# A change to a kernel

A Trainium2 kernel in raw Bass. Each change is traced through the code before it is run; then its result is given, and at the end why.

## The inputs

From the reference program:

~~~python
kernel_name = 'mk_adaln_ffn_d1_seqx_r4_8bed85'
~~~

The reference program's inputs, by name, type and shape:

~~~text
x: float32 [64, 64, 1024]
cond_128: float32 [64, 128]
fside_S_0: float32 [64]
L0_cond_weight: float32 [64, 16, 9]
L0_cond_c_weight: float32 [64, 128]
L0_ffn_gate: float32 [8, 16]
L0_ffn_kernel: float32 [1024, 1024]
L0_ffn_bias: float32 [1024]
L0_ffn_lora_A: float32 [16, 32, 1024]
L0_ffn_lora_B: float32 [16, 1024, 32]
L0_ffn_lora_A_shared: float32 [32, 1024]
L0_ffn_lora_B_shared: float32 [1024, 32]
~~~

## The kernel

This version passes the check below. Parts that the changes do not touch are left out, as marked.

~~~python
import numpy as np
import concourse.bass as bass
from concourse import mybir
from contextlib import ExitStack
F32 = mybir.dt.float32
F32R = mybir.dt.float32r
ALU = mybir.AluOpType
ACT = mybir.ActivationFunctionType
AX = mybir.AxisListType
P = 128
NS, C, L = 64, 64, 1024
D = 1024
G, CG, TAPS = 4, 16, 9
CD = 128
NL, R = 16, 32
NB = 8
SB = NS // NB
J = 8
CH, CL = 4, 4
MB = L // J + 1
HALO = TAPS // 2
KC = 8
R8, RQ = 8, R // 8
STACK = 3 * R
ROWS = STACK + 2
PAD = J - 1
WIN = 2 * J
XM = [0, 17, 33, 49, 66, 82, 98, 114, MB]
XC = len(XM) - 1
XH = 4
XSPLIT = XM[XH]
XLOAD = XSPLIT * J - HALO
FIRST = ((0, 0), (1, 0), (0, 1), (1, 1))
ORDER = ((0, 0), (0, 1), (1, 0), (1, 1))
CT = 4
# ... lines 36 to 47 stand in the diff
            return ctx.enter_context(nc.sbuf_tensor(name, shape, dt))
        def ps(name, shape):
            return ctx.enter_context(nc.psum_tensor(name, shape, F32))
        def sem(name):
            return ctx.enter_context(nc.semaphore(name))
        def early(*specs):
            with ExitStack() as own:
                return [own.enter_context(nc.sbuf_tensor(*s)) for s in specs]
        w_hi = sb("w_hi", [P, KC, D], F32R)
        w_raw, = early(("w_raw", [P, KC, D], F32))
        w_lo = sb("w_lo", [P, KC, D], F32R)
        y_hi0, y_lo0 = sb("y_hi0", [P, 2, KC, P], F32R), sb("y_lo0", [P, 2, KC, P], F32R)
        z_all, as_rep, bs_rep = early(("z_all", [C, WIN, CG, J], F32), ("as_rep", [P, L], F32),
                                      ("bs_rep", [P, R, R], F32))
        y_hi1, y_lo1 = sb("y_hi1", [P, 2, KC, P], F32R), sb("y_lo1", [P, 2, KC, P], F32R)
        _, be_raw = early(("res_front", [P, 2, D], F32), ("be_raw", [P, RQ, 512], F32))
        _, be_lo = early(("res_front2", [P, 2, D], F32), ("be_lo", [P, RQ, 512], F32R))
# ... lines 65 to 88 stand in the diff
        ident = sb("ident", [P, P])
        gmix = sb("gmix", [P, NB, R8])
        y_hi, y_lo = (y_hi0, y_hi1), (y_lo0, y_lo1)
        main = [ps(f"main{i}", [P, D]) for i in range(2)]
        conv = [ps(f"conv{i}", [P, 512]) for i in range(2)]
        spare = ps("spare", [P, 512])
        rank = ps("rank", [P, 512])
        ident_ready, halo_zero, pad_zero = sem("ident_ready"), sem("halo_zero"), sem("pad_zero")
        cw_in, cond_in, cbias_in, gate_in = sem("cw_in"), sem("cond_in"), sem("cbias_in"), sem("gate_in")
# ... lines 98 to 104 stand in the diff
        gate_cp, gate_tr, diag_done, gmix_done = sem("gate_cp"), sem("gate_tr"), sem("diag_done"), sem("gmix_done")
        bs_turned, bs_hi, bs_lo = sem("bs_turned"), sem("bs_hi"), sem("bs_lo")
        as_hi, as_lo = sem("as_hi"), sem("as_lo")
        bias_split, ones_put = sem("bias_split"), sem("ones_put")
        w_mm, w_sum, whi_done, wlo_done = sem("w_mm"), sem("w_sum"), sem("whi_done"), sem("wlo_done")
        a_mm, a_done, b_mm, b_turned = sem("a_mm"), sem("a_done"), sem("b_mm"), sem("b_turned")
        be_hid, be_lod, be_out, b_first = sem("be_hid"), sem("be_lod"), sem("be_out"), sem("b_first")
        x0_hi, x0_lo, x0_pool, y0_lo = sem("x0_hi"), sem("x0_lo"), sem("x0_pool"), sem("y0_lo")
        x_loaded, xt_done, xhi_done, xlo_done = sem("x_loaded"), sem("xt_done"), sem("xhi_done"), sem("xlo_done")
        conv_ready, conv_free = sem("conv_ready"), sem("conv_free")
        y_turned, yhi_done, ylo_done = sem("y_turned"), sem("yhi_done"), sem("ylo_done")
        ahi_done, acur_done, b_loaded = sem("ahi_done"), sem("acur_done"), sem("b_loaded")
        ax_ready, ax_half, ax_summed = sem("ax_ready"), sem("ax_half"), sem("ax_summed")
        axhi_done, axlo_done = sem("axhi_done"), sem("axlo_done")
        tile_done, main_free = sem("tile_done"), sem("main_free")
        res_in = [sem(f"res_in{g}") for g in range(G)]
        stored = [sem(f"stored{g}") for g in range(G)]
        block = ctx.enter_context(nc.Block())
        def y_part(y, h, t, mh):
# ... lines 124 to 132 stand in the diff
            return t.rearrange("p (q m h l) -> p q h m l", m=32, h=4, l=2)[:, :, :, :, jl]
        def w_bank(m):
            return (spare, rank)[m % 2][:, :]
        def a_out(q):
            return conv[q % 2][:, :].rearrange("p (b k m) -> p b k m", b=2, m=32)
# ... lines 138 to 182 stand in the diff
                                 b_scratch[part, bass.ds(b, 1), :, :].rearrange("a r d -> r a d")).then_inc(b_loaded, 16)
            def store(b, g):
                sp.wait_ge(main_free, b * G + (g + 1))
                put(b, g)
            def put(b, g):
                sp.dma_start(out_t[g, bass.ds(b * SB, SB)], res[:, g, :]).then_inc(stored[g], 16)
            sp.wait_ge(bs_hi, 1)
# ... lines 190 to 203 stand in the diff
                for oh in range(2):
                    for bq in range(2):
                        row = oh * 64 + bq * R
                        sp.dma_start(b_scratch[i, bq * 4:(bq + 1) * 4, :, oh * 512:(oh + 1) * 512].rearrange("b r d -> r b d"),
                                     part[row:row + R, :, :].bitcast(F32)).then_inc(be_out, 16)
            sp.wait_ge(b_first, 96)
# ... lines 210 to 212 left out
            def turns(b, more_x=True, more_res=True):
                sp.wait_ge(main_free, b * G + 1)
                if not (isinstance(b, int) and b == 0):
# ... lines 216 to 218 left out
                if more_x:
                    sp.wait_ge(xt_done, (b + 2) * XC)
                    load_x(b + 2)
# ... lines 222 to 229 left out
            def begin(b):
                sp.wait_ge(tile_done, b * G)
# ... lines 232 to 239 left out
            begin(NB - 2)
            turns(NB - 2, more_x=False)
            begin(NB - 1)
            turns(NB - 1, more_x=False, more_res=False)
            for h in range(2):
                sp.wait_ge(main_free, NB * G + h)
                half = slice(h * 512, (h + 1) * 512)
                sp.dma_start(out_t[G - 1, (NB - 1) * SB:NB * SB, :, half], res[:, G - 1, half]).then_inc(stored[G - 1], 16)
            for g in range(G):
                sp.wait_ge(stored[g], 16 * (NB + (g == G - 1)))
        @block.gpsimd
        def _(pool):
            nc.gpsimd.memset(ident[:, :], 0.0).then_inc(ident_ready, 1)
            pool.wait_ge(ident_ready, 1)
            nc.gpsimd.affine_select(out=ident[:, :], in_=ident[:, :], compare_op=ALU.not_equal, fill=1.0,
                                    base=0, pattern=[[-1, P]], channel_multiplier=1).then_inc(ident_ready, 1)
            nc.gpsimd.memset(ones[:, :], 1.0).then_inc(biasrep_done, 1)
            pool.wait_ge(cbias_in, 16)
            nc.gpsimd.tensor_copy(bias_rep[:, :, :, :], cbias[:, :].rearrange("a (g c) -> a g c", g=G)
                                  .unsqueeze(2).broadcast_to([1, G, J, CG])).then_inc(biasrep_done, 1)
            for half in range(2):
                if half == 1:
# ... lines 262 to 268 stand in the diff
                    for jl in range(2):
                        pool.wait_ge(as_hi, jl + 1)
                        nc.gpsimd.tensor_tensor(ordered(as_st[2 * R:STACK], jl), natural(as_rep[2 * R:STACK, :], jl),
                                                ordered(as_st[2 * R:STACK], jl).bitcast(F32), ALU.subtract).then_inc(as_lo, 1)
# ... lines 273 to 284 stand in the diff
                pool.wait_ge(yhi_done, u * CT + (i + 1))
                nc.gpsimd.tensor_tensor(y_part(y_lo, h, t, mh), y_stage[:, i % 2, :],
                                        y_part(y_hi, h, t, mh).bitcast(F32), ALU.subtract).then_inc(ylo_done, 1)
            def w_low(k):
                pool.wait_ge(whi_done, k + 1)
                nc.gpsimd.tensor_tensor(w_lo[:, k, :], w_raw[:, k, :], w_hi[:, k, :].bitcast(F32),
                                        ALU.subtract).then_inc(wlo_done, 1)
            def a_low(b):
                pool.wait_ge(ahi_done, b + 1)
                nc.gpsimd.tensor_tensor(
                    a_cur[:, :, 1, :].rearrange("p (a k) r -> p a k r", a=1),
# ... lines 296 to 319 stand in the diff
                    for i in range(CT):
                        y_low(u + 1, 1 - h, i)
                        if low and i >= 2:
                            x_low(u + 2, h, i - 2)
                if low and h == 1:
                    a_low(b + 1)
            x_low(2, 0, 0)
            x_low(2, 0, 1)
            unit(0, 1)
            with pool.Fori(1, NB - 1) as b:
                unit(b, 0)
                unit(b, 1)
            unit(NB - 1, 0, low=False)
# ... lines 333 to 353 stand in the diff
                        nc.scalar.activation(ordered(as_st[0:STACK], jl), natural(as_rep[0:STACK, :], jl),
# ... lines 355 to 369 stand in the diff
            def a_high(b):
                nc.scalar.activation(a_cur[:, :, 0, :].rearrange("p (a k) r -> p a k r", a=1),
                                     a_eff[:, bass.ds(b, 1), :, :], ACT.Copy).then_inc(ahi_done, 1)
            def ax_high(u):
                act.wait_ge(ax_ready, u + 1)
                nc.scalar.activation(ax_sum[:, :], rank[R:2 * R, 0:2 * P], ACT.Copy).then_inc(ax_half, 1)
# ... lines 376 to 406 stand in the diff
                ax_high(u)
                if low and h == 1:
                    a_high(b + 1)
                if y:
                    for i in range(CT):
                        y_high(u + 1, 1 - h, i)
                        if low and i >= 2:
                            if h == 0 and i == 2:
                                act.wait_ge(xt_done, b * XC + 2 * XC)
                            x_high(u + 2, h, i - 2)
            act.wait_ge(xt_done, 2 * XC)
# ... lines 418 to 420 left out
            with act.Fori(1, NB - 1) as b:
                unit(b, 0)
                unit(b, 1)
            unit(NB - 1, 0, low=False)
            unit(NB - 1, 1, y=False, low=False)
        @block.vector
        def _(dve):
            nc.vector.memset(w_pad[:, :, 0:PAD], 0.0).then_inc(pad_zero, 1)
            nc.vector.memset(w_pad[:, :, PAD + TAPS:], 0.0).then_inc(pad_zero, 1)
            nc.vector.memset(x_in[:, :, 0:HALO], 0.0).then_inc(halo_zero, 1)
            nc.vector.memset(x_in[:, :, HALO + L:], 0.0).then_inc(halo_zero, 1)
            dve.wait_ge(ident_ready, 2)
            nc.vector.tensor_reduce(diag[:, :], ident[:, :].rearrange("p (n r) -> p r n", r=R8), AX.X, ALU.add).then_inc(diag_done, 1)
            dve.wait_ge(pad_zero, 2)
            dve.wait_ge(cw_in, 16)
            wide = PAD + TAPS + PAD
            nc.vector.tensor_copy(z_all[:, :, :, :], bass.AP(w_pad[:, :, :].tensor, 0, [[CG * wide, C], [1, WIN], [wide, CG], [1, J]])
                                  ).then_inc(z_done, 1)
# ... lines 439 to 446 stand in the diff
                nc.vector.tensor_tensor(t_lo[:, :, w * J:(w + 1) * J, :].rearrange("p g s c -> p s g c"),
                                        main[0][:, w * 512:(w + 1) * 512].rearrange("p (s g c) -> p s g c", s=J, g=G),
                                        part.bitcast(F32), ALU.subtract).then_inc(tlo_done, 1)
# ... lines 450 to 459 stand in the diff
            def y_tile(b, h, i, order=ORDER, first=False):
                u = b * 2 + h
                t, mh = order[i]
                dve.wait_ge(conv_ready, u * CT + (i + 1))
                if not (first and i < 2):
                    dve.wait_ge(y_turned, u * CT + (i - 1))
                term = ctx_all[:, 2 * h + t, bass.ds(b * SB, SB)].unsqueeze(1).broadcast_to([P, 64, SB])
                nc.vector.tensor_tensor(y_add[:, i % 2, :].rearrange("p (m n) -> p m n", n=SB),
                                        conv[i % 2][:, :].rearrange("p (m n) -> p m n", n=SB),
                                        term, ALU.add).then_inc(conv_free, 1)
                if first and i >= 2:
                    dve.wait_ge(y0_lo, i - 1)
                elif not first and isinstance(u, int) and u == 1 and i < 2:
                    dve.wait_ge(y0_lo, i + 3)
                elif not first:
                    dve.wait_ge(ylo_done, u * CT + (i - 1 - CT))
                dve.wait_ge(conv_free, u * CT + (i + 1))
                nc.vector.transpose(y_stage[:, i % 2, :].rearrange("p (a l n c) -> p a n l c", a=2, l=2, n=SB),
                                    y_add[:, i % 2, :].rearrange("p (a m n) -> p a n m", a=2, n=SB)).then_inc(y_turned, 1)
            def y_first_low(i):
                t, mh = FIRST[i]
                dve.wait_ge(yhi_done, i + 1)
                nc.vector.tensor_tensor(y_part(y_lo, 0, t, mh), y_stage[:, i % 2, :],
# ... lines 483 to 489 stand in the diff
                dve.wait_ge(kern_in[k // 2], 64)
                dve.wait_ge(w_mm, m + 1)
                nc.vector.tensor_tensor(w_raw[:, k, half], w_bank(m), w_raw[:, k, half], ALU.add).then_inc(w_sum, 1)
            def a_turn(q):
                dve.wait_ge(a_mm, q + 1)
                nc.vector.transpose(a_eff[:, :, :, q * R8:(q + 1) * R8].rearrange("p (h b) k r -> p h k b r", h=2),
                                    a_out(q)).then_inc(a_done, 1)
            def b_turn(s):
                dve.wait_ge(b_mm, s + 1)
# ... lines 499 to 549 stand in the diff
                dve.wait_ge(axhi_done, u * 2 + 2)
                nc.vector.tensor_tensor(ax_st[2 * R:STACK, :], ax_sum[:, :],
                                        ax_st[0:R, :].bitcast(F32), ALU.subtract).then_inc(axlo_done, 1)
            def finish(b, g):
                dve.wait_ge(tile_done, b * G + (g + 1))
                dve.wait_ge(res_in[g], b * 16 + 16)
                nc.vector.tensor_tensor(res[:, g, :], main[g % 2][:, :], res[:, g, :], ALU.add).then_inc(main_free, 1)
            def unit(b, h, y=True, turn=True):
# ... lines 558 to 560 left out
                if y:
                    y_tile(nb, nh, 0)
                if turn and h == 0:
                    x_turns(b + 1, 0, 4)
                if y:
                    y_tile(nb, nh, 1)
                if turn and h == 0:
                    x_turns(b + 1, 4, XC)
                finish(b, 2 * h)
                if y:
                    y_tile(nb, nh, 2)
# ... lines 572 to 583 left out
            dve.wait_ge(res_in[G - 1], NB * 16)
            for h in range(2):
                half = slice(h * 512, (h + 1) * 512)
                dve.wait_ge(tile_done, NB * G + h)
# ... lines 588 to 590 left out
        def _(pe):
            mm = nc.tensor.matmul
# ... lines 593 to 602 left out
            nc.tensor.transpose(rank[:, NS:NS + C], cw_nat[:, :], ident[0:C, 0:C]).then_inc(cond_tr, 1)
            pe.wait_ge(cond_cp, 1)
# ... lines 605 to 611 left out
            def convolve(b, h, i, order=ORDER, first=False):
                u = b * 2 + h
                t, mh = order[i]
                if first:
                    pe.wait_ge((x0_lo, x0_pool)[t], mh + 1)
                else:
                    pe.wait_ge(xlo_done, u * 2 + (t + 1))
                if not (first and i < 2):
                    pe.wait_ge(conv_free, u * CT + (i - 1))
                n = 0
                for w in range(2):
                    rows = slice(mh * 64 + w, mh * 64 + w + 64)
                    at = J - J * w
                    for lhs, rhs in ((t_hi, x_hi), (t_hi, x_lo), (t_lo, x_hi)):
                        last = mm(conv[i % 2][:, :], lhs[:, 2 * h + t, at:at + J, :].rearrange("p s c -> p (s c)"),
                                  rhs[:, t, rows, :].rearrange("p m n -> p (m n)"), start=n == 0, stop=n == 5)
                        n += 1
                last.then_inc(conv_ready, 1)
            def merge(m):
                if m < 2:
                    pe.wait_ge(as_lo, 2)
                    pe.wait_ge(bs_lo, 1)
                    pe.wait_ge(gmix_done, 1)
                    pe.wait_ge(ctx_done, 1)
                else:
                    pe.wait_ge(w_sum, m - 1)
                mm(w_bank(m), as_st[0:STACK, m // 2, :], bs_st[0:STACK, (m % 2) * 512:(m % 2 + 1) * 512],
                   start=True, stop=True).then_inc(w_mm, 1)
            def mix_a(q):
                pe.wait_ge(la_in[q], 16)
                if q < 2:
                    pe.wait_ge(conv_free, 2 * CT)
                else:
                    pe.wait_ge(a_done, q - 1)
                for bh in range(2):
                    for jh in range(4):
                        last = mm(a_out(q)[jh * 32:(jh + 1) * 32, bh].rearrange("p k m -> p (k m)"),
                                  gmix[:, bh * 4:bh * 4 + 4, :].rearrange("p b r -> p (b r)"),
                                  la[:, q, :].rearrange("p (a m h l) -> p a l m h", a=4, m=32, h=4)[:, :, :, :, jh],
                                  start=True, stop=True)
                last.then_inc(a_mm, 1)
# ... lines 653 to 666 stand in the diff
                for lhs, rhs, first in ((yh, w_hi, True), (yh, w_lo, False), (yl, w_hi, False)):
                    for n in halves:
                        mm(main[t][:, n * 512:(n + 1) * 512], lhs, rhs[:, k, n * 512:(n + 1) * 512],
                           start=k == 0 and first, stop=False)
# ... lines 671 to 677 stand in the diff
                    lhs = a_cur[:, k, :, :].rearrange("p a r -> p (a r)")
                    for y in (y_hi, y_lo):
                        last = mm(rank[0:2 * R, 0:2 * P], lhs, y[h][:, :, k, :],
# ... lines 681 to 731 stand in the diff
                nb, nh = (b, 1) if h == 0 else (b + 1, 0)
                pe.wait_ge(ylo_done, u * CT - 2)
                pe.wait_ge(main_free, u * 2 - 1)
                for k in range(4):
                    dense(h, 0, k)
                pe.wait_ge(ylo_done, u * CT)
# ... lines 738 to 740 left out
                if y and not late:
                    convolve(nb, nh, 0)
                for k in range(4, KC):
                    dense(h, 0, k)
                if y and late:
                    pe.wait_ge(b_turned, RQ)
                    convolve(nb, nh, 0)
                pe.wait_ge(axlo_done, u + 1)
                if not (isinstance(b, int) and b == 0):
# ... lines 750 to 792 left out
~~~

## The check

Each version is built for the chip and then run in the instruction-level simulator with its race detector on. The run must end, and the outputs must be finite and agree with the reference within bounds. A version can fail by a data race, a semaphore race, a deadlock, NaN or inf, wrong values, a read of memory that it has not written, or a refusal by the build. The simulator fills memory that was never written with NaN and refuses most reads of bytes that still belong to an earlier tile.

## Change 1, to the kernel above

~~~diff
--- before.py
+++ after.py
@@ -36,12 +36,13 @@
 def adaln_ffn(nc, x, cond, cond_bias, conv_w, cond_w, gate, kern, bias,
               lora_a, lora_b, lora_as, lora_bs, out):
     b_scratch = nc.dram_tensor("b_scratch", [2, NB, R, D], F32, kind="Internal").ap()
-    x_v = x.rearrange("n (g ch cl) l -> g ch n cl l", g=G, ch=CH)
+    x_v = x.rearrange("n (g ch cl) l -> ch (n g) cl l", g=G, ch=CH)
     x_t = x.rearrange("n (g co) l -> g n co l", g=G)
     out_t = out.rearrange("n (g co) l -> g n co l", g=G)
     kern_v = kern.rearrange("(ma mm jh jl) d -> ma jh mm (jl d)", ma=4, mm=32, jh=4)
-    la_v = lora_a.rearrange("n (q r) l -> q n r l", q=RQ)
-    lb_v = lora_b.rearrange("n (oh o8 ol) r -> oh n o8 (ol r)", oh=2, o8=R8)
+    la_v = lora_a.rearrange("n (r q) l -> (n r) q l", q=RQ)
+    lb_v = lora_b.rearrange("n (o8 ol) r -> (n o8) (ol r)", o8=R8)
+    bias_v = bias.rearrange("(o8 oh ol) -> oh o8 ol", o8=R8, oh=2)
     ctx = ExitStack()
     with ctx:
         def sb(name, shape, dt=F32):
@@ -65,24 +66,24 @@
         bs_t, _, as_st, bs_st = early(("bs_t", [P, D], F32), ("res_mid", [P, D], F32),
                                       ("as_st", [P, KC, P], F32R), ("bs_st", [P, D], F32R))
         res = sb("res", [P, G, D])
-        bias_nat, bias_hi, bias_lo = early(("bias_nat", [1, D], F32), ("bias_hi", [1, D], F32R),
-                                           ("bias_lo", [1, D], F32R))
         la, = early(("la", [P, RQ, L], F32))
-        lb, = early(("lb", [P, 2, 2048], F32))
         be_hi = sb("be_hi", [P, RQ, 512], F32R)
         ax_st, ax_sum = sb("ax_st", [P, 2 * P], F32R), sb("ax_sum", [R, 2 * P])
         a_cur = sb("a_cur", [P, KC, 2, R], F32R)
         sb("front_rest", [P, D])
+        lb, = early(("lb", [P, 2, 2048], F32))
         x_in = sb("x_in", [P, CL, L + 2 * HALO])
-        x_tr = sb("x_tr", [P, G, MB, SB])
+        x_tr = sb("x_tr", [P, MB, SB, G])
         x_hi, x_lo = sb("x_hi", [P, 2, MB, SB], F32R), sb("x_lo", [P, 2, MB, SB], F32R)
         t_hi, t_lo = sb("t_hi", [P, G, WIN, CG], F32R), sb("t_lo", [P, G, WIN, CG], F32R)
         y_add, y_stage = sb("y_add", [P, 2, 512]), sb("y_stage", [P, 2, 512])
-        (w_pad, cond_nat, cw_nat, cond_t, cw_rep, cbias, bias_rep, ones, gate_nat, gate_rep, diag) = early(
+        (w_pad, cond_nat, cw_nat, cond_t, cw_rep, cbias, bias_rep, ones, gate_nat, gate_rep, diag,
+         bias_nat, bias_hi, bias_lo) = early(
             ("w_pad", [C, CG, PAD + TAPS + PAD], F32), ("cond_nat", [NS, CD], F32), ("cw_nat", [C, CD], F32),
             ("cond_t", [CD, NS], F32), ("cw_rep", [P, G, J, CG], F32), ("cbias", [1, C], F32),
             ("bias_rep", [1, G, J, CG], F32), ("ones", [1, NS], F32), ("gate_nat", [NB, NL], F32),
-            ("gate_rep", [NB, NL, R8], F32), ("diag", [P, R8], F32))
+            ("gate_rep", [NB, NL, R8], F32), ("diag", [P, R8], F32),
+            ("bias_nat", [16, 64], F32), ("bias_hi", [16, 64], F32R), ("bias_lo", [16, 64], F32R))
         a_eff = sb("a_eff", [P, NB, KC, R])
         b_cur = sb("b_cur", [P, D], F32R)
         ctx_all = sb("ctx_all", [P, G, NS])
@@ -98,7 +99,7 @@
         as_in, bs_in, bias_in, bias_put = sem("as_in"), sem("bs_in"), sem("bias_in"), sem("bias_put")
         x_first = [sem(f"x_first{i}") for i in range(2)]
         kern_in = [sem(f"kern_in{ma}") for ma in range(4)]
-        la_in, lb_in = [sem(f"la_in{q}") for q in range(RQ)], [sem(f"lb_in{h}") for h in range(2)]
+        la_in, lb_in = [sem(f"la_in{q}") for q in range(RQ)], sem("lb_in")
         z_done, t_tr, thi_done, tlo_done = sem("z_done"), sem("t_tr"), sem("thi_done"), sem("tlo_done")
         cond_tr, cond_cp, cwrep_done, biasrep_done = sem("cond_tr"), sem("cond_cp"), sem("cwrep_done"), sem("biasrep_done")
         ctx_mm, ctx_done = sem("ctx_mm"), sem("ctx_done")
@@ -124,9 +125,9 @@
             return y[h][:, t, 4 * mh:4 * mh + 4, :].rearrange("p k s -> p (k s)")
         def x_part(t, half):
             m0, m1 = ((0, XSPLIT), (XSPLIT, MB))[half]
-            return t[:, m0:m1, :].rearrange("p m n -> p (m n)")
-        def whole(t):
-            return t.rearrange("p m n -> p (m n)")
+            return t[:, m0:m1, :]
+        def b_half(n):
+            return b_cur[0:ROWS, :].rearrange("p (oh o8 ol) -> p o8 oh ol", oh=2, o8=R8)[:, 4 * n:4 * n + 4]
         def ordered(t, jl):
             return t.rearrange("p (q l) (h m) -> p q l h m", l=2, h=4)[:, :, jl]
         def natural(t, jl):
@@ -138,45 +139,38 @@
         def load_first(eng, half, chs):
             at, end = ((0, XLOAD), (XLOAD, L))[half]
             for ch in chs:
-                for g in range(G):
-                    row = ch * 32 + g * SB
-                    eng.dma_start(x_in[row:row + SB, :, HALO + at:HALO + end],
-                                  x_v[g, ch, 0:SB, :, at:end]).then_inc(x_first[half], 16)
+                eng.dma_start(x_in[ch * 32:(ch + 1) * 32, :, HALO + at:HALO + end],
+                              x_v[ch, 0:32, :, at:end]).then_inc(x_first[half], 16)
+        def load_w(eng, ma, jhs):
+            for jh in jhs:
+                eng.dma_start(w_raw[jh * 32:(jh + 1) * 32, 2 * ma:2 * ma + 2, :].rearrange("m j d -> m (j d)"),
+                              kern_v[ma, jh]).then_inc(kern_in[ma], 16)
+        def load_shared(eng, q):
+            eng.dma_start(as_rep[q * R:(q + 1) * R, :], lora_as).then_inc(as_in, 16)
+            eng.dma_start(bs_rep[q * R:(q + 1) * R, :, :], lora_bs.rearrange("(p o) r -> p o r", p=R)).then_inc(bs_in, 16)
         @block.sync
         def _(sp):
             load_first(sp, 0, (0, 1))
-            for q in range(3):
-                sp.dma_start(as_rep[q * R:(q + 1) * R, :], lora_as).then_inc(as_in, 16)
-                sp.dma_start(bs_rep[q * R:(q + 1) * R, :, :],
-                             lora_bs.rearrange("(p o) r -> p o r", p=R)).then_inc(bs_in, 16)
-            load_first(sp, 1, range(CH))
-            sp.dma_start(gate_nat[:, :], gate).then_inc(gate_in, 16)
-            sp.dma_start(bias_nat[:, :], bias.rearrange("(a d) -> a d", a=1)).then_inc(bias_in, 16)
-            def load_w(ma):
-                for jh in range(4):
-                    sp.dma_start(w_raw[jh * 32:(jh + 1) * 32, 2 * ma:2 * ma + 2, :].rearrange("m j d -> m (j d)"),
-                                 kern_v[ma, jh]).then_inc(kern_in[ma], 16)
-            load_w(0)
+            load_shared(sp, 0)
+            load_shared(sp, 1)
+            load_first(sp, 1, (0, 1))
+            for oh in range(2):
+                sp.dma_start(bias_nat[oh * 8:(oh + 1) * 8, :], bias_v[oh]).then_inc(bias_in, 16)
+            for ma in range(4):
+                load_w(sp, ma, (0, 1))
+            for q in range(RQ):
+                sp.dma_start(la[:, q, :], la_v[:, q, :]).then_inc(la_in[q], 16)
+            sp.wait_ge(xt_done, XC)
+            sp.dma_start(lb[:, :, :].rearrange("p h f -> p (h f)"), lb_v).then_inc(lb_in, 16)
             sp.wait_ge(bias_split, 2)
             for i, t in enumerate((bias_hi, bias_lo)):
                 sp.dma_start(b_cur[STACK + i:STACK + i + 1, :].bitcast(F32), t[:, :].bitcast(F32)).then_inc(bias_put, 16)
-            load_w(1)
-            sp.wait_ge(bias_put, 32)
-            for q in range(RQ):
-                sp.dma_start(la[:, q, :], la_v[q]).then_inc(la_in[q], 16)
-            load_w(2)
-            load_w(3)
-            sp.wait_ge(a_mm, RQ)
-            for h in range(2):
-                sp.dma_start(lb[:, h, :], lb_v[h]).then_inc(lb_in[h], 16)
             def load_res(b, g):
                 sp.dma_start(res[:, g, :], x_t[g, bass.ds(b * SB, SB)]).then_inc(res_in[g], 16)
             def load_x(b):
                 for ch in range(CH):
-                    for g in range(G):
-                        row = ch * 32 + g * SB
-                        sp.dma_start(x_in[row:row + SB, :, HALO:HALO + L],
-                                     x_v[g, ch, bass.ds(b * SB, SB)]).then_inc(x_loaded, 16)
+                    sp.dma_start(x_in[ch * 32:(ch + 1) * 32, :, HALO:HALO + L],
+                                 x_v[ch, bass.ds(b * 32, 32)]).then_inc(x_loaded, 16)
             def load_b(b):
                 for q, part in enumerate((0, 1, 0)):
                     sp.dma_start(b_cur[q * R:(q + 1) * R, :].bitcast(F32).rearrange("r (a d) -> r a d", a=1),
@@ -190,14 +184,15 @@
             sp.wait_ge(bs_lo, 1)
             load_res(0, 0)
             load_res(0, 1)
-            sp.wait_ge(xt_done, XC)
-            load_x(1)
             sp.wait_ge(be_hid, 1)
             sp.wait_ge(be_lod, 1)
             for oh in range(2):
                 for q, part in enumerate((be_hi, be_lo, be_hi)):
                     sp.dma_start(b_cur[q * R:(q + 1) * R, oh * 512:(oh + 1) * 512].bitcast(F32),
                                  part[oh * 64:oh * 64 + R, 0, :].bitcast(F32)).then_inc(b_first, 16)
+            sp.wait_ge(b_mm, RQ)
+            sp.wait_ge(halo_zero, 4)
+            load_x(1)
             sp.wait_ge(be_hid, RQ)
             sp.wait_ge(be_lod, RQ)
             for i, part in enumerate((be_hi, be_lo)):
@@ -262,7 +257,7 @@
                     pool.wait_ge(as_lo, 2)
                     pool.wait_ge(bs_lo, 1)
                 pool.wait_ge(x0_hi, 2 * half + 2)
-                nc.gpsimd.tensor_tensor(x_part(x_lo[:, 1], half), x_part(x_tr[:, 1], half),
+                nc.gpsimd.tensor_tensor(x_part(x_lo[:, 1], half), x_part(x_tr[:, :, :, 1], half),
                                         x_part(x_hi[:, 1], half).bitcast(F32), ALU.subtract).then_inc(x0_pool, 1)
                 if half == 0:
                     pool.wait_ge(x0_pool, 1)
@@ -273,12 +268,9 @@
                     pool.wait_ge(bs_hi, 1)
                     nc.gpsimd.tensor_tensor(bs_st[R:2 * R, :], bs_t[R:2 * R, :], bs_st[R:2 * R, :].bitcast(F32),
                                             ALU.subtract).then_inc(bs_lo, 1)
-            pool.wait_ge(bias_split, 1)
-            nc.gpsimd.tensor_tensor(bias_lo[:, :], bias_nat[:, :], bias_hi[:, :].bitcast(F32),
-                                    ALU.subtract).then_inc(bias_split, 1)
             def x_low(u, h, t, count=1):
                 pool.wait_ge(xhi_done, u * 2 + (t + 1))
-                nc.gpsimd.tensor_tensor(whole(x_lo[:, t]), whole(x_tr[:, 2 * h + t]), whole(x_hi[:, t]).bitcast(F32),
+                nc.gpsimd.tensor_tensor(x_lo[:, t], x_tr[:, :, :, 2 * h + t], x_hi[:, t].bitcast(F32),
                                         ALU.subtract).then_inc(xlo_done, count)
             def y_low(u, h, i, order=ORDER):
                 t, mh = order[i]
@@ -296,24 +288,28 @@
                     a_eff[:, bass.ds(b, 1), :, :],
                     a_cur[:, :, 0, :].bitcast(F32).rearrange("p (a k) r -> p a k r", a=1),
                     ALU.subtract).then_inc(acur_done, 1)
-            x_low(1, 1, 0, count=3)
             w_low(0)
             w_low(1)
+            pool.wait_ge(bias_split, 1)
+            nc.gpsimd.tensor_tensor(bias_lo[:, :], bias_nat[:, :], bias_hi[:, :].bitcast(F32),
+                                    ALU.subtract).then_inc(bias_split, 1)
+            x_low(1, 1, 0, count=3)
+            w_low(2)
             x_low(1, 1, 1)
+            w_low(3)
             y_low(1, 1, 0)
+            w_low(4)
             y_low(1, 1, 1)
-            w_low(2)
-            w_low(3)
+            w_low(5)
+            w_low(6)
             y_low(1, 1, 2)
+            w_low(7)
             y_low(1, 1, 3)
-            for k in range(4, KC):
-                w_low(k)
+            a_low(0)
             for b4 in range(RQ):
                 pool.wait_ge(be_hid, b4 + 1)
                 nc.gpsimd.tensor_tensor(be_lo[:, b4, :], be_raw[:, b4, :], be_hi[:, b4, :].bitcast(F32),
                                         ALU.subtract).then_inc(be_lod, 1)
-                if b4 == 0:
-                    a_low(0)
             def unit(b, h, y=True, low=True):
                 u = b * 2 + h
                 if y:
@@ -333,21 +329,29 @@
         @block.scalar
         def _(act):
             act.dma_start(w_pad[:, :, PAD:PAD + TAPS], conv_w).then_inc(cw_in, 16)
-            load_first(act, 0, (2, 3))
             act.dma_start(cond_nat[:, :], cond).then_inc(cond_in, 16)
             act.dma_start(cw_nat[:, :], cond_w).then_inc(cond_in, 16)
+            load_first(act, 0, (2, 3))
             act.dma_start(cbias[:, :], cond_bias.rearrange("(a c) -> a c", a=1)).then_inc(cbias_in, 16)
+            act.dma_start(gate_nat[:, :], gate).then_inc(gate_in, 16)
+            load_shared(act, 2)
+            load_first(act, 1, (2, 3))
+            act.wait_ge(cond_tr, 1)
+            nc.scalar.activation(cond_t[:, :], rank[:, 0:NS], ACT.Copy).then_inc(cond_cp, 1)
             for w in range(2):
                 act.wait_ge(t_tr, w + 1)
                 nc.scalar.activation(t_hi[:, :, w * J:(w + 1) * J, :].rearrange("p g s c -> p s g c"),
                                      main[0][:, w * 512:(w + 1) * 512].rearrange("p (s g c) -> p s g c", s=J, g=G),
                                      ACT.Copy).then_inc(thi_done, 1)
-            act.wait_ge(cond_tr, 1)
-            nc.scalar.activation(cond_t[:, :], rank[:, 0:NS], ACT.Copy).then_inc(cond_cp, 1)
+            act.wait_ge(gate_in, 16)
+            nc.scalar.activation(gate_rep[:, :, :], gate_nat[:, :].unsqueeze(2).broadcast_to([NB, NL, R8]),
+                                 ACT.Copy).then_inc(gate_cp, 1)
+            for ma in range(4):
+                load_w(act, ma, (2, 3))
             for half in range(2):
                 act.wait_ge(xt_done, (half + 1) * XH)
                 for t in range(2):
-                    nc.scalar.activation(x_part(x_hi[:, t], half), x_part(x_tr[:, t], half), ACT.Copy).then_inc(x0_hi, 1)
+                    nc.scalar.activation(x_part(x_hi[:, t], half), x_part(x_tr[:, :, :, t], half), ACT.Copy).then_inc(x0_hi, 1)
                 if half == 0:
                     act.wait_ge(as_in, 48)
                     for jl in range(2):
@@ -355,15 +359,13 @@
                                              ACT.Copy).then_inc(as_hi, 1)
                     act.wait_ge(bs_turned, 1)
                     nc.scalar.activation(bs_st[0:STACK, :], bs_t[0:STACK, :], ACT.Copy).then_inc(bs_hi, 1)
-            act.wait_ge(bias_in, 16)
-            nc.scalar.activation(bias_hi[:, :], bias_nat[:, :], ACT.Copy).then_inc(bias_split, 1)
             def y_high(u, h, i, order=ORDER):
                 t, mh = order[i]
                 act.wait_ge(y_turned, u * CT + (i + 1))
                 nc.scalar.activation(y_part(y_hi, h, t, mh), y_stage[:, i % 2, :], ACT.Copy).then_inc(yhi_done, 1)
             def x_high(u, h, t):
                 act.wait_ge(conv_ready, u * CT + (2 * t + 2 - CT))
-                nc.scalar.activation(whole(x_hi[:, t]), whole(x_tr[:, 2 * h + t]), ACT.Copy).then_inc(xhi_done, 1)
+                nc.scalar.activation(x_hi[:, t], x_tr[:, :, :, 2 * h + t], ACT.Copy).then_inc(xhi_done, 1)
             def w_high(k):
                 act.wait_ge(w_sum, 2 * k + 2)
                 nc.scalar.activation(w_hi[:, k, :], w_raw[:, k, :], ACT.Copy).then_inc(whi_done, 1)
@@ -376,31 +378,35 @@
                 act.wait_ge(ax_summed, u + 1)
                 for q in range(2):
                     nc.scalar.activation(ax_st[q * R:(q + 1) * R, :], ax_sum[:, :], ACT.Copy).then_inc(axhi_done, 1)
+            def x_high_first(t, count):
+                act.wait_ge(conv_ready, t + 3)
+                nc.scalar.activation(x_hi[:, t], x_tr[:, :, :, 2 + t], ACT.Copy).then_inc(xhi_done, count)
             y_high(0, 0, 0, FIRST)
             y_high(0, 0, 1, FIRST)
-            act.wait_ge(conv_ready, 3)
-            nc.scalar.activation(whole(x_hi[:, 0]), whole(x_tr[:, 2]), ACT.Copy).then_inc(xhi_done, 3)
+            w_high(0)
+            x_high_first(0, 3)
             y_high(0, 0, 2, FIRST)
-            w_high(0)
+            w_high(1)
+            x_high_first(1, 1)
             y_high(0, 0, 3, FIRST)
-            act.wait_ge(conv_ready, CT)
-            nc.scalar.activation(whole(x_hi[:, 1]), whole(x_tr[:, 3]), ACT.Copy).then_inc(xhi_done, 1)
-            w_high(1)
-            y_high(1, 1, 0)
-            y_high(1, 1, 1)
+            act.wait_ge(bias_in, 32)
+            nc.scalar.activation(bias_hi[:, :], bias_nat[:, :], ACT.Copy).then_inc(bias_split, 1)
             w_high(2)
             w_high(3)
+            y_high(1, 1, 0)
+            w_high(4)
+            y_high(1, 1, 1)
+            w_high(5)
+            w_high(6)
             y_high(1, 1, 2)
+            w_high(7)
             y_high(1, 1, 3)
-            for k in range(4, KC):
-                w_high(k)
+            act.wait_ge(a_done, RQ)
+            a_high(0)
             act.wait_ge(b_mm, RQ)
             act.wait_ge(b_turned, RQ)
             for b4 in range(RQ):
                 nc.scalar.activation(be_hi[:, b4, :], be_raw[:, b4, :], ACT.Copy).then_inc(be_hid, 1)
-                if b4 == 0:
-                    act.wait_ge(a_done, RQ)
-                    a_high(0)
             ax_high(0)
             def unit(b, h, y=True, low=True):
                 u = b * 2 + h
@@ -439,8 +445,6 @@
             dve.wait_ge(cond_cp, 1)
             nc.vector.tensor_copy(cw_rep[:, :, :, :], rank[:, NS:NS + C].rearrange("p (g c) -> p g c", g=G)
                                   .unsqueeze(2).broadcast_to([P, G, J, CG])).then_inc(cwrep_done, 1)
-            dve.wait_ge(bs_in, 48)
-            nc.vector.transpose(bs_t[0:STACK, :].rearrange("r (p o) -> r o p", p=R), bs_rep[0:STACK, :, :]).then_inc(bs_turned, 1)
             def t_low(w):
                 dve.wait_ge(thi_done, w + 1)
                 part = t_hi[:, :, w * J:(w + 1) * J, :].rearrange("p g s c -> p s g c")
@@ -450,10 +454,12 @@
             def x_turn(b, c):
                 m0, m1 = XM[c], XM[c + 1]
                 blocks = x_in[:, :, :].rearrange("p c (m j) -> p m c j", j=J)[:, m0:m1]
-                nc.vector.transpose(x_tr[:, :, m0:m1, :].rearrange("p g m n -> p m g n"), blocks).then_inc(xt_done, 1)
+                nc.vector.transpose(x_tr[:, m0:m1, :, :].rearrange("p m n g -> p m (n g)"), blocks).then_inc(xt_done, 1)
             def x_turns(b, c0, c1):
                 if c0 == 0:
-                    dve.wait_ge(x_loaded, b * 256)
+                    dve.wait_ge(x_loaded, b * 64)
+                    if isinstance(b, int) and b == 1:
+                        dve.wait_ge(halo_zero, 4)
                     dve.wait_ge(xlo_done, b * 4)
                 for c in range(c0, c1):
                     x_turn(b, c)
@@ -483,7 +489,7 @@
                                         y_part(y_hi, 0, t, mh).bitcast(F32), ALU.subtract).then_inc(y0_lo, 1)
             def x_first_low(half):
                 dve.wait_ge(x0_hi, 2 * half + 1)
-                nc.vector.tensor_tensor(x_part(x_lo[:, 0], half), x_part(x_tr[:, 0], half),
+                nc.vector.tensor_tensor(x_part(x_lo[:, 0], half), x_part(x_tr[:, :, :, 0], half),
                                         x_part(x_hi[:, 0], half).bitcast(F32), ALU.subtract).then_inc(x0_lo, 1)
             def w_add(m):
                 k, half = m // 2, slice((m % 2) * 512, (m % 2 + 1) * 512)
@@ -499,51 +505,57 @@
                 nc.vector.transpose(
                     be_raw[:, :, :].rearrange("p b (o i) -> p i b o", o=R8)[:, s * 16:(s + 1) * 16],
                     conv[s % 2][:, :].rearrange("p (i r) -> p i r", r=R)).then_inc(b_turned, 1)
+            dve.wait_ge(halo_zero, 2)
+            dve.wait_ge(x_first[0], 64)
+            for c in range(XH):
+                x_turn(0, c)
             t_low(0)
             t_low(1)
-            dve.wait_ge(halo_zero, 2)
-            dve.wait_ge(x_first[0], 256)
-            for c in range(XH):
-                x_turn(0, c)
             x_first_low(0)
             dve.wait_ge(ctx_mm, 1)
             nc.vector.tensor_copy(ctx_all[:, :, :], rank[:, 256:512].rearrange("p (g n) -> p g n", g=G)).then_inc(ctx_done, 1)
-            dve.wait_ge(gate_in, 16)
-            nc.vector.tensor_copy(gate_rep[:, :, :], gate_nat[:, :].unsqueeze(2).broadcast_to([NB, NL, R8])).then_inc(gate_cp, 1)
-            dve.wait_ge(x_first[1], 256)
+            dve.wait_ge(bs_in, 48)
+            nc.vector.transpose(bs_t[0:STACK, :].rearrange("r (p o) -> r o p", p=R), bs_rep[0:STACK, :, :]).then_inc(bs_turned, 1)
+            dve.wait_ge(diag_done, 1)
+            dve.wait_ge(gate_tr, 1)
+            nc.vector.tensor_tensor(gmix[:, :, :], diag[:, :].unsqueeze(1).broadcast_to([P, NB, R8]),
+                                    rank[:, P:P + NB].unsqueeze(2).broadcast_to([P, NB, R8]), ALU.mult).then_inc(gmix_done, 1)
+            dve.wait_ge(ctx_done, 1)
+            dve.wait_ge(x_first[1], 64)
             for c in range(XH, XC):
                 x_turn(0, c)
+            y_tile(0, 0, 0, FIRST, first=True)
             x_first_low(1)
-            dve.wait_ge(diag_done, 1)
-            dve.wait_ge(ctx_done, 1)
-            y_tile(0, 0, 0, FIRST, first=True)
             y_tile(0, 0, 1, FIRST, first=True)
             y_first_low(0)
             y_first_low(1)
-            dve.wait_ge(gate_tr, 1)
-            nc.vector.tensor_tensor(gmix[:, :, :], diag[:, :].unsqueeze(1).broadcast_to([P, NB, R8]),
-                                    rank[:, P:P + NB].unsqueeze(2).broadcast_to([P, NB, R8]), ALU.mult).then_inc(gmix_done, 1)
-            y_tile(0, 0, 2, FIRST, first=True)
             w_add(0)
             w_add(1)
+            y_tile(0, 0, 2, FIRST, first=True)
             y_first_low(2)
+            w_add(2)
+            w_add(3)
             y_tile(0, 0, 3, FIRST, first=True)
-            w_add(2)
             y_first_low(3)
-            w_add(3)
-            y_tile(0, 1, 0)
-            y_tile(0, 1, 1)
             for m in range(4, 8):
                 w_add(m)
+            y_tile(0, 1, 0)
+            w_add(8)
+            w_add(9)
+            y_tile(0, 1, 1)
+            for m in range(10, 14):
+                w_add(m)
             y_tile(0, 1, 2)
+            w_add(14)
+            w_add(15)
             y_tile(0, 1, 3)
             for q in range(RQ):
                 a_turn(q)
-            for m in range(8, 16):
-                w_add(m)
+            nc.vector.memset(ax_st[STACK:ROWS, :].bitcast(F32), 1.0).then_inc(ones_put, 1)
             for s in range(RQ):
                 b_turn(s)
-            nc.vector.memset(ax_st[STACK:ROWS, :].bitcast(F32), 1.0).then_inc(ones_put, 1)
+            nc.vector.memset(x_in[:, :, 0:HALO], 0.0).then_inc(halo_zero, 1)
+            nc.vector.memset(x_in[:, :, HALO + L:], 0.0).then_inc(halo_zero, 1)
             def ax_steps(u):
                 dve.wait_ge(ax_half, u + 1)
                 nc.vector.tensor_tensor(ax_sum[:, :], rank[0:R, 0:2 * P], ax_sum[:, :], ALU.add).then_inc(ax_summed, 1)
@@ -653,14 +665,13 @@
             def mix_b(s):
                 if s < 2:
                     pe.wait_ge(a_done, RQ)
-                    pe.wait_ge(lb_in[s], 16)
+                    pe.wait_ge(lb_in, 16)
                 else:
                     pe.wait_ge(b_turned, s - 1)
                 for oh in range(2):
-                    if s == 0 and oh == 1:
-                        pe.wait_ge(lb_in[1], 16)
                     last = mm(conv[s % 2][oh * 64:(oh + 1) * 64, :], gmix[:, :, :].rearrange("p b r -> p (b r)"),
-                              lb[:, oh, s * 512:(s + 1) * 512], start=True, stop=True)
+                              lb[:, oh, s * 512:(s + 1) * 512].rearrange("p (i r q) -> p i q r", r=R8, q=RQ),
+                              start=True, stop=True)
                 last.then_inc(b_mm, 1)
             def dense(h, t, k, halves=(0, 1)):
                 yh, yl = y_hi[h][:, t, k, :], y_lo[h][:, t, k, :]
@@ -671,7 +682,7 @@
             def lowrank(t, halves=(0, 1)):
                 for n in halves:
                     last = mm(main[t][:, n * 512:(n + 1) * 512], ax_st[0:ROWS, t * P:(t + 1) * P],
-                              b_cur[0:ROWS, n * 512:(n + 1) * 512], start=False, stop=True)
+                              b_half(n), start=False, stop=True)
                 last.then_inc(tile_done, 1)
             def with_a(h):
                 for k in range(KC):
@@ -681,51 +692,59 @@
                                   start=k == 0 and y is y_hi, stop=k == KC - 1 and y is y_lo)
                 last.then_inc(ax_ready, 1)
             pe.wait_ge(tlo_done, 2)
-            for i in range(CT):
-                convolve(0, 0, i, FIRST, first=True)
-                if i == 0:
-                    pe.wait_ge(gate_cp, 1)
-                    mm(rank[:, P:P + NB], gate_rep[:, :, :].rearrange("b n r -> b (n r)"), ident[0:NB, 0:NB],
-                       start=True, stop=True).then_inc(gate_tr, 1)
-            for m in range(4):
+            convolve(0, 0, 0, FIRST, first=True)
+            pe.wait_ge(gate_cp, 1)
+            mm(rank[:, P:P + NB], gate_rep[:, :, :].rearrange("b n r -> b (n r)"), ident[0:NB, 0:NB],
+               start=True, stop=True).then_inc(gate_tr, 1)
+            convolve(0, 0, 1, FIRST, first=True)
+            merge(0)
+            merge(1)
+            convolve(0, 0, 2, FIRST, first=True)
+            merge(2)
+            merge(3)
+            convolve(0, 0, 3, FIRST, first=True)
+            def chunk(k, tiles=(0, 1)):
+                if 0 in tiles:
+                    pe.wait_ge(y0_lo, 2 if k < 4 else 4)
+                    pe.wait_ge(wlo_done, k + 1)
+                for t in tiles:
+                    dense(0, t, k)
+            chunk(0)
+            merge(4)
+            merge(5)
+            chunk(1)
+            merge(6)
+            merge(7)
+            convolve(0, 1, 0)
+            chunk(2)
+            merge(8)
+            merge(9)
+            convolve(0, 1, 1)
+            chunk(3)
+            for m in range(10, 14):
                 merge(m)
-            convolve(0, 1, 0)
-            convolve(0, 1, 1)
-            for m in range(4, 8):
-                merge(m)
-            pe.wait_ge(y0_lo, 2)
-            def chunk(k):
-                pe.wait_ge(wlo_done, k + 1)
-                if k == 4:
-                    pe.wait_ge(y0_lo, 4)
-                dense(0, 0, k)
-                dense(0, 1, k)
-            chunk(0)
-            chunk(1)
             convolve(0, 1, 2)
+            chunk(4)
+            merge(14)
+            merge(15)
             convolve(0, 1, 3)
-            chunk(2)
-            chunk(3)
             for q in range(RQ):
                 mix_a(q)
-            for m in range(8, 12):
-                merge(m)
-            chunk(4)
-            for m in range(12, 16):
-                merge(m)
-            chunk(5)
-            chunk(6)
+            chunk(5, (0,))
             for s in range(RQ):
                 mix_b(s)
-            chunk(7)
+            chunk(5, (1,))
             pe.wait_ge(acur_done, 1)
             pe.wait_ge(w_sum, 2 * KC)
             with_a(0)
+            chunk(6)
+            chunk(7, (0,))
             pe.wait_ge(axlo_done, 1)
             pe.wait_ge(ones_put, 1)
             pe.wait_ge(bias_put, 32)
             pe.wait_ge(b_first, 96)
             lowrank(0)
+            chunk(7, (1,))
             lowrank(1)
             def unit(b, h, y=True, late=False, final=False):
                 u = b * 2 + h
~~~

### Trace

1. Hunks in order.
 - Views: `x_v` puts (n g) on rows; `la_v`, `lb_v`, `bias_v` regroup ranks and output columns.
 - Allocation: `lb` now lies under `x_in`; `bias_nat/hi/lo` become [16,64] at the end of the `early` group before `a_eff`; `x_tr` becomes [P,MB,SB,G].
 - `lb_in` is one semaphore; `b_half` reads `b_cur` permuted.
 - SP: fewer, larger loads; `wait_ge(bias_put, 32)` removed; `load_x(1)` waits for `b_mm` and `halo_zero` 4.
 - Pool: `bias_lo`, `w_low`, `a_low` moved.
 - ACT: `gate_rep` copy and `gate_cp` arrive here from DVE; `cond_t` moves before `t_hi`; `w_high` and `a_high` reordered.
 - DVE: turns, `bs_t`, `gmix`, `w_add` reordered; two new halo memsets.
 - PE: chunks and merges interleaved; `mix_b` permutes its rhs.

2. Does the row regrouping of x hold? `x_v` has n stride 64*L and g stride 16*L, so (n g) is one stride with row n*4+g. `x_tr[:, m0:m1]` as `p m (n g)` receives that 32-row block, and the readers take `x_tr[:, :, :, g]`, shape [P,129,8], the shape of `x_hi[:, t]`. `x_first` counts 4 DMAs of 16 per half, giving 64; `x_loaded` counts 64 per batch. Both waits match.

3. Do ranks and columns agree? `la[:, q]` holds rank r*4+q at row n*8+r, so `a_eff` position q*8+r is rank r*4+q. `mix_b` reads `(i r q) -> i q r`, the same position. `lb` rows are n*8+o8 with o = o8*128+oh*64+ol; `b_cur` keeps (oh o8 ol); `b_half(n)` reads o8 from 4n to 4n+3, then oh, ol, which is natural order. `bias_v` stores the same order, so the values agree.

4. Is `lb` safe under `x_in`? 16384 bytes lie within 16512. The load waits for `xt_done` 8, the last read of batch 0. `mix_b` finishes at `b_mm` 4, which `b_turn(3)` awaits before DVE rewrites the halos. SP waits for `halo_zero` 4 before `load_x(1)`, and `x_turns` for b = 1 waits for it too. The reuse closes.

5. `la` covers `be_hi` (8 KiB), `ax_st`, `ax_sum`, `a_cur` and `front_rest`: 8+1+1+2+4 = 16 KiB. `a_high(0)` waits for `a_done` 4, after every `mix_a`; the ones memset follows `a_turn(3)`, which waited for `a_mm` 4. No live read of `la` remains.

6. Where do the bias tiles end? Group bytes: 1472+512+512+256+2048+256+2048+256+64+512+32 = 7968. `bias_nat` is 7968–8224, `bias_hi` 8224–8480, `bias_lo` 8480–8736, if nothing is padded. `a_eff` is 8*8*32*4 = 8192 bytes, so the last two lie under the start of `b_cur`, on partitions 0–15. The `b_first` DMAs write `b_cur` rows 0–95, those bytes included. They wait for `be_hid` and `be_lod`, not for `bias_put`; the only printed wait on `bias_put` is PE's, before `lowrank(0)`. The bias DMAs that read `bias_hi` and `bias_lo` were issued earlier on the same queue. The Trainium skill, on DMA, gives the completion semaphore as the ordering an author has. This pair is therefore not semaphore-ordered.

7. Does `a_turn` overwrite `bias_nat` too soon? `bias_lo` precedes `y_low(1,1,0)` on Pool, and `y_tile(0,1,2)` waits for `ylo_done` 1 before DVE reaches `a_turn`. That overlap closes.

8. Which waits did the DVE `gate_rep` copy carry? Formerly DVE did `tensor_copy(ctx_all, rank[:, 256:512])`, then the `gate_rep` copy with `gate_cp`. PE's `pe.wait_ge(gate_cp, 1)` before `mm(rank[:, P:P + NB], ...)` therefore also meant that DVE had finished reading `rank`. Now ACT increments `gate_cp` after `gate_in` and the two `t_hi` copies, none of which depends on the `ctx_all` read.

9. Does another wait order that pair? PE's path is `tlo_done` 2, `convolve(0,0,0)` with `x0_lo` 1, `gate_cp` 1, then the gate matmul. On DVE, `t_low(0)`, `t_low(1)` and `x_first_low(0)` all come before the `ctx_all` copy, so `tlo_done` 2 and `x0_lo` 1 are met before that copy. `ctx_done` is awaited only in `merge(0)` and `merge(1)`, later in PE order. No printed wait covers it; the PE lines before `tlo_done` are partly omitted.

10. Do the two accesses conflict? `rank` is [P,512] fp32, one 2 KiB bank. The matmul writes columns 128–135 on all 128 partitions; DVE reads columns 256–511 on all 128. The columns are disjoint but bank and quadrants are the same. The Trainium skill on PSUM states that a TensorE write and a VectorE read on one bank and quadrant collide whether or not the bytes overlap, and asks for a semaphore guard by bank. The guard went with the moved copy.

11. Do the remaining `rank` users hold? `cond_t` on ACT waits for `cond_tr`, `cw_rep` on DVE waits for `cond_cp`, and `gmix` follows `gate_tr`. `merge(1)` waits for `gmix_done` and `ctx_done`. Each of these is guarded.

12. Does the new interleaving deadlock? `gmix` on DVE needs `gate_tr`, which follows only `convolve(0,0,0)`. `merge(2)` needs `w_sum` 1 from `w_add(0)`, which follows `y_tile(0,0,1)` and `convolve(0,0,1)`. `chunk(2)` needs `wlo_done` 3, behind `x_low(1,1,0)`, which needs `conv_ready` 3. `w_add(8)` follows `y_tile(0,1,0)`, and `convolve(0,1,0)` is issued before `merge(8)`. No cycle appears.

13. Weighing: the values are consistent and the waits progress. The gate matmul against the `ctx_all` read of `rank` has lost its ordering and comes early; the `b_cur` overlay pair comes later and points the same way. The convolution may separate the first pair in time, but no semaphore does. The forecast is a race report, most likely on the `rank` bank.

Verdict before the run: it fails with a data race (chance of passing: 14 in 100).

### Result

The version failed with a data race.

~~~text
PsumBankConflict: PSUM bank conflict (core 0): PE WRITE(rank) and the earlier DVE READ(rank) both use PSUM bank 7, partitions 0-31, and nothing orders them: the earlier instruction is DVE instruction #15 and engine PE is only synchronized with DVE instructions through #14.
Prior Instruction I-707 : DVE TensorCopy wait:S[ctx_mm]>=1 out=[dt.float32@ctx_all_set:[[256, 128], [1, 256]]] in=[dt.float32@rank_set+256:[[512, 128], [1, 256]]]  update:S[ctx_done]++1
Current Instruction I-1171 :  PE Matmult wait:S[gate_cp]>=1 out=[dt.float32@rank_set+128:[[512, 128], [1, 8]]] in=[dt.float32@ident_set:[[128, 8], [1, 8]], dt.float32@gate_rep_set:[[128, 8], [1, 128]]] start_tensor_calc=True stop_tensor_calc=True tile_size=(32, 128) tile_position=(0, 0)  update:S[gate_tr]++1
~~~

## Trying a fix

Steps 8 to 10 found this: DVE #15 is the `ctx_all` copy; PE, synchronized through #14, issues the `gate_tr` matmul into bank 7. PE must await `ctx_done`. Step 6's overlay is the same slip: `b_first` writes over `bias_hi` and `bias_lo` need `bias_put` 32.

~~~diff
--- before.py
+++ after.py
@@ -185,4 +185,5 @@
             load_res(0, 0)
             load_res(0, 1)
+            sp.wait_ge(bias_put, 32)
             sp.wait_ge(be_hid, 1)
             sp.wait_ge(be_lod, 1)
@@ -695,4 +696,5 @@
             convolve(0, 0, 0, FIRST, first=True)
             pe.wait_ge(gate_cp, 1)
+            pe.wait_ge(ctx_done, 1)
             mm(rank[:, P:P + NB], gate_rep[:, :, :].rearrange("b n r -> b (n r)"), ident[0:NB, 0:NB],
                start=True, stop=True).then_inc(gate_tr, 1)
~~~

The DVE copy precedes every DVE wait on `gate_tr`, and its `ctx_mm` matmul likely stands in the omitted PE setup, so waiting for `ctx_done` 1 closes the bank pair without a cycle. Both bias DMAs are issued before the new SP wait, whose count of 32 they supply, and their reads then end before `b_cur` is rewritten. No space or count changes. A further fault in omitted lines is the main remaining risk, and the smaller one. Chance of passing: 82 in 100.

The patched version passed the check.

The run confirms that the patched version passes; it was not run on a chip. `pe.wait_ge(ctx_done, 1)` cures the `rank` fault. It makes the gate matmul wait for the `ctx_all` copy, an overlap given up. The SP wait for `bias_put` 32 orders step 6's pair, but no run tested either hunk alone. That the `ctx_mm` matmul comes earlier on PE was a guess at left-out lines; the run ended without a deadlock.

## Why change 1 failed

The rule that decides the case is the check's: two engines may not use one PSUM bank and quadrant unless something orders them. Before the change, DVE's program order protected the lines: the `ctx_all` copy stood before the `gate_rep` copy that incremented `gate_cp`.

The PSUM page of the Trainium skill says that a TensorE write and a VectorE read in one bank and quadrant at once raise `PSUM_COLLISION` and can return wrong data, even at disjoint columns. A chip is therefore harmed whenever the two overlap. The convolution in between may keep them apart in time, but nothing guarantees it; not run.

The trace in hindsight. Steps 8 to 10 decided it: the moved copy, the missing order and the shared bank.

Step 9 is false in one phrase, "`ctx_done` is awaited only in `merge(0)` and `merge(1)`": DVE also has `dve.wait_ge(ctx_done, 1)`. The finding stands, since that wait does not order PE.

Step 9 also rested on partly omitted PE lines; the message's #14 settles that.

Step 6's second fault, with 7968 bytes before `bias_nat`, recounts correctly, but no run reported it: the first run stopped on another pair, and the patched version already waits for `bias_put` 32 before the `b_first` DMAs. If nothing is padded, the bias tiles still lie under `a_eff` and `b_cur` there.

To carry over. When an instruction that increments a semaphore moves to another engine, list what the old engine's program order made that wait cover, and check PSUM sharing by bank and quadrant rather than by column.
